# A change to a kernel

A Trainium2 kernel in raw Bass. Each change is traced through the code before it is run; then its result is given, and at the end why.

## The inputs

From the reference program:

~~~python
kernel_name = 'mk_adaln_ffn_d1_seqx_r4_6b18a5'
_drawn_inputs = setup_inputs
def setup_inputs(seed: int=0):
    np.random.seed(seed)
    _w = jnp.asarray
    def _rec_inputs():
        import jax
        import jax.numpy as jnp
        _rk = jax.random.key(seed)
        x = -0.000125 + 0.9999 * jax.random.normal(jax.random.fold_in(_rk, 1), (8, 256, 1024), jnp.float32)
        _lenS = 256 - jax.random.randint(jax.random.fold_in(_rk, 7), (8,), 0, max(1, 256 // 4) + 1, jnp.int32)
        _lenS2 = 256 - jax.random.randint(jax.random.fold_in(_rk, 8), (8,), 0, max(1, 256 // 4) + 1, jnp.int32)
        itok_B_3_7 = jax.random.randint(jax.random.fold_in(_rk, 11), (8,), 3, 8, jnp.int32)
        return (x, itok_B_3_7)
    x, itok_B_3_7 = _rec_inputs()
    def _L0_cond_setup():
        import jax, jax.numpy as jnp
        import numpy as np
        MAX_LORAS, OUT, IN = (8, 1024, 1024)
        B, S = (4, 512)
        key = jax.random.key(seed)
        k1, k2, k3 = jax.random.split(key, 3)
        x = jax.random.normal(k1, (B, S, IN), dtype=jnp.float32)
        weight = jax.random.normal(k2, (MAX_LORAS, OUT, IN), dtype=jnp.float32) * 0.02
        adapter_ids = jax.random.randint(k3, (B,), 0, MAX_LORAS, dtype=jnp.int32)
        return {'x': x, 'weight': weight, 'adapter_ids': adapter_ids}
    _L0_cond_all = _L0_cond_setup()
    _L0_cond_in = {k: v for k, v in _L0_cond_all.items() if k in ('weight',)}
    del _L0_cond_all
    def _L0_ffn_setup():
        import jax, jax.numpy as jnp
        import numpy as np
        NUM_EXPERTS = 4
        HIDDEN = 1024
        RANK = 8
        ALPHA = 8.0
        SCALE = ALPHA / RANK
        key = jax.random.key(seed)
        ks = jax.random.split(key, 6)
        B, T, H, E, R = (4, 1024, HIDDEN, NUM_EXPERTS, RANK)
        x = jax.random.normal(ks[0], (B, T, H), dtype=jnp.float32)
        W_up = jax.random.normal(ks[1], (H, H), dtype=jnp.float32) / np.sqrt(H)
        gate_w = jax.random.normal(ks[2], (E, H), dtype=jnp.float32) / np.sqrt(H)
        expert_bias = jnp.zeros((E,), dtype=jnp.float32)
        lora_A = jax.random.normal(ks[3], (E, R, H), dtype=jnp.float32) / np.sqrt(H)
        lora_B = jax.random.normal(ks[4], (E, H, R), dtype=jnp.float32) * 0.01
        return {'x': x, 'W_up': W_up, 'gate_w': gate_w, 'expert_bias': expert_bias, 'lora_A': lora_A, 'lora_B': lora_B}
    _L0_ffn_all = _L0_ffn_setup()
    _L0_ffn_in = {k: v for k, v in _L0_ffn_all.items() if k in ('W_up', 'gate_w', 'expert_bias', 'lora_A', 'lora_B')}
    del _L0_ffn_all
    return {'x': x, 'itok_B_3_7': itok_B_3_7, 'L0_cond_weight': _L0_cond_in['weight'], 'L0_ffn_W_up': _L0_ffn_in['W_up'], 'L0_ffn_gate_w': _L0_ffn_in['gate_w'], 'L0_ffn_expert_bias': _L0_ffn_in['expert_bias'], 'L0_ffn_lora_A': _L0_ffn_in['lora_A'], 'L0_ffn_lora_B': _L0_ffn_in['lora_B']}
def setup_inputs(seed=0):
    import zlib
    import numpy as np
    out = dict(_drawn_inputs(seed))
    spreads = {'L0_ffn_expert_bias': (0.0, 0.8)}
    factors = {'L0_ffn_gate_w': 4.311, 'L0_ffn_lora_A': 3.694, 'L0_ffn_lora_B': 3.695}
    for name, (base, spread) in spreads.items():
        noise = np.random.default_rng([zlib.crc32(name.encode()), seed]).standard_normal(out[name].shape)
        drawn = base * np.exp(spread * noise) if base else spread * noise
        out[name] = jnp.asarray(drawn.astype(out[name].dtype))
    for name, factor in factors.items():
        out[name] = (out[name] * factor).astype(out[name].dtype)
    return out
~~~

## The kernel

This version passes the check below.

~~~python
from contextlib import ExitStack
import concourse.bass as bass
from concourse import mybir
P = 128
F32 = mybir.dt.float32
F32R = mybir.dt.float32r
ALU = mybir.AluOpType
AX_X = mybir.AxisListType.X
A11, S1, A12, A22, S2, S3, S4 = range(7)
A21 = S1
B11, B21, B22, T1, T2, T3, T4 = range(7)
B12 = T4
def build(nc, xT, x, ids, w, w_up, gl, lora_b, bias, out):
    B, S, H = x.shape
    KC = H // P
    OC = H // P
    T = S // P
    A = w.shape[0] // OC
    E = bias.shape[1]
    ER = lora_b.shape[0]
    R = ER // E
    GL = ER + E
    Q = OC // 2
    HALF = H // 2
    RAWS = 7
    RING = 4
    AHEAD = 3
    HALVES = 2
    HK = KC // HALVES
    QUARTERS = 4
    QK = KC // QUARTERS
    XQ = 4
    XK = KC // XQ
    XD = 2
    XS = KC // XD
    UNITS = 8
    PLAIN = 2
    QUART = HALF // 2
    GATED = (B11, B21, T2, T3)
    GATES = ((B11, 0), (B21, 1), (T2, 1), (T3, 2))
    THIN = (B22, T1, T4)
    PARTS = 7
    SUMS = 5
    STEPS = 9
    WARM = 18
    BLOCKS = B * OC
    assert T == 2 and 4 * ER == P and HALF == 512 and B >= 4 and 2 * GL <= P
    def splits_at(b, c):
        n = b * OC + c + AHEAD
        if c < OC - AHEAD or (b == 1 and c == 5) or (b > PLAIN and c < OC - 1):
            return (n,) if n < BLOCKS else ()
        return ()
    def splits_after(b):
        done = [n for c in range(OC) for n in splits_at(b, c)]
        return range(done[-1] + 1, min((b + 1) * OC + AHEAD, BLOCKS))
    UNIT_AT = {(0, 5): 0, (0, 6): 1, (0, 7): 2}
    UNITS_AFTER = range(3, UNITS)
    parts_before = [4 * min(b, PLAIN) + PARTS * max(b - PLAIN, 0) for b in range(B + 1)]
    rows_before = [4 * min(b, PLAIN) + 11 * max(b - PLAIN, 0) for b in range(B + 1)]
    sums_before = [SUMS * max(b - PLAIN, 0) for b in range(B + 1)]
    gates_before = [2 * min(b, PLAIN) + 4 * max(b - PLAIN, 0) for b in range(B + 1)]
    products_before = [PARTS * max(b - PLAIN, 0) for b in range(B + 1)]
    with ExitStack() as ctx:
        spot = (nc.sbuf_base + 31) // 32 * 32
        def place(shape):
            nonlocal spot
            at, n = spot, 4
            for d in shape[1:]:
                n *= d
            spot += (n + 31) // 32 * 32
            assert spot <= nc.sbuf_top, (spot, nc.sbuf_top)
            return at
        def sb(name, shape, dt=F32):
            return nc.alloc_sbuf_tensor_at(name, shape, dt, offset=place(shape))
        def sb_over(first, second, shape):
            at = place(shape)
            return (nc.alloc_sbuf_tensor_at(first, shape, F32, offset=at),
                    nc.alloc_sbuf_tensor_at(second, shape, F32R, offset=at))
        w_raw, w_lo = sb_over("w_raw", "w_lo", [P, RAWS, KC * P])
        w_hi = sb("w_hi", [P, RING, KC * P], F32R)
        x_at = place([P, 2, KC, S])
        x_raw = nc.alloc_sbuf_tensor_at("x_raw", [P, 2, KC, S], F32, offset=x_at)
        x_hilo = nc.alloc_sbuf_tensor_at("x_hilo", [P, 2, KC, S], F32R, offset=x_at)
        wide_stage, wide_hi = sb_over("wide_stage", "wide_hi", [P, len(GATED), Q, HALF + GL])
        thin_stage, thin_hi = sb_over("thin_stage", "thin_hi", [P, len(THIN), Q, HALF])
        wide_raw, wide_lo = sb_over("wide_raw", "wide_lo", [P, len(GATED), Q, HALF + GL])
        thin_raw, thin_lo = sb_over("thin_raw", "thin_lo", [P, len(THIN), Q, HALF])
        y_at = place([P, PARTS, Q, 2, P])
        y_raw = nc.alloc_sbuf_tensor_at("y_raw", [P, PARTS, Q, 2, P], F32, offset=y_at)
        y_parts = nc.alloc_sbuf_tensor_at("y_parts", [P, PARTS, Q, 2, P], F32R, offset=y_at)
        y_slot = Q * 2 * P * 4
        gl_raw = nc.alloc_sbuf_tensor_at("gl_raw", [P, 3 * Q, GL], F32, offset=y_at + S2 * y_slot)
        lb_raw = nc.alloc_sbuf_tensor_at("lb_raw", [P, H], F32, offset=y_at + S3 * y_slot)
        warm_f = nc.alloc_sbuf_tensor_at("warm_f", [P, 2 * S], F32, offset=y_at + S4 * y_slot)
        warm = nc.alloc_sbuf_tensor_at("warm", [P, 2 * S], F32R, offset=y_at + S4 * y_slot)
        small = sb("small", [P, 2, S])
        rows = sb("rows", [P, T, H])
        lb_parts = sb("lb_parts", [P, H], F32R)
        bias_sb = sb("bias_sb", [P, E])
        rank = sb("rank", [P, E])
        eye_f, eye = sb_over("eye_f", "eye", [P, P])
        g_kept = sb("g_kept", [P, 2, GL])
        zg = sb("zg", [P, T, GL])
        lg = sb("lg", [P, T, E])
        lmax = sb("lmax", [P, T])
        top = sb("top", [P, T, E])
        score = sb("score", [P, T, E])
        smax = sb("smax", [P, T])
        pick = sb("pick", [P, T, E])
        zm = sb("zm", [P, T, ER])
        z_parts = sb("z_parts", [P, T, P], F32R)
        zT = sb("zT", [P, T, P], F32R)
        def bank(name):
            return ctx.enter_context(nc.psum_tensor(name, [P, 512], F32))
        ps_y = [bank(f"ps_y{i}") for i in range(2)]
        def banks(name):
            return ctx.enter_context(nc.psum_tensor(name, [P, 2, 512], F32))
        ps_u, ps_v, ps_p = (banks(f"ps_{n}") for n in ("u", "v", "p"))
        ps_plain = {(0, 0): ps_u, (0, 1): ps_p[:, 0, :], (1, 0): ps_v, (1, 1): ps_p[:, 1, :]}
        def out_cols(ps):
            return ps[:, :, 0:QUART]
        def gate_out(ps):
            return ps[:, 1, QUART:QUART + GL]
        def sem(name):
            return ctx.enter_context(nc.semaphore(name))
        x_raw_in = [sem(f"x_raw_in{d}") for d in range(XD)]
        w_raw_in = [sem(f"w_raw_in{s}") for s in range(RAWS)]
        up_raw_in = [sem(f"up_raw_in{u}") for u in range(UNITS)]
        stage_in = {q: sem(f"stage_in{q}") for q in (T1, T2, T3, T4)}
        rows_in = [sem(f"rows_in{t}") for t in range(T)]
        gl_in = sem("gl_in")
        lb_in = sem("lb_in")
        bias_in = sem("bias_in")
        warm_step = sem("warm_step")
        warm_ready = sem("warm_ready")
        x_hi_ready = sem("x_hi_ready")
        x_ready = sem("x_ready")
        w_hi_ready = sem("w_hi_ready")
        w_ready = sem("w_ready")
        block_done = sem("block_done")
        up_hi_ready = sem("up_hi_ready")
        up_ready = sem("up_ready")
        t_sum = sem("t_sum")
        t_hi_ready = sem("t_hi_ready")
        t_ready = sem("t_ready")
        gl_sum = sem("gl_sum")
        gl_hi_ready = sem("gl_hi_ready")
        gl_ready = sem("gl_ready")
        lb_hi_ready = sem("lb_hi_ready")
        lb_ready = sem("lb_ready")
        eye_step = sem("eye_step")
        eye_ready = sem("eye_ready")
        rank_ready = sem("rank_ready")
        y_small_ready = sem("y_small_ready")
        y_full_ready = sem("y_full_ready")
        y_sum = sem("y_sum")
        y_hi_ready = sem("y_hi_ready")
        y_ready = sem("y_ready")
        product_done = sem("product_done")
        g_step = sem("g_step")
        z_done = sem("z_done")
        z_step = sem("z_step")
        z_parts_ready = sem("z_parts_ready")
        zt_done = sem("zt_done")
        zt_ready = sem("zt_ready")
        out_done = sem("out_done")
        row_step = sem("row_step")
        stored = [sem(f"stored{t}") for t in range(T)]
        block = ctx.enter_context(nc.Block())
        def up_hi(q, ks, cols=slice(0, HALF)):
            return wide_hi[:, GATED.index(q), ks, cols] if q in GATED else thin_hi[:, THIN.index(q), ks, cols]
        def up_stage(q, ks):
            return (wide_stage[:, GATED.index(q), ks, 0:HALF] if q in GATED else thin_stage[:, THIN.index(q), ks, :])
        def up_lo(q, ks, cols=slice(0, HALF)):
            return wide_lo[:, GATED.index(q), ks, cols] if q in GATED else thin_lo[:, THIN.index(q), ks, cols]
        def up_raw(q, ks):
            return wide_raw[:, GATED.index(q), ks, 0:HALF] if q in GATED else thin_raw[:, THIN.index(q), ks, :]
        def gate_hi(q):
            return wide_hi[:, GATED.index(q), :, HALF:HALF + GL]
        def gate_lo(q):
            return wide_lo[:, GATED.index(q), :, HALF:HALF + GL]
        def quarter_of(u):
            r, j, h = u // 4, u // 2 % 2, u % 2
            return ((B11, B12), (B21, B22))[r][h], slice(2 * j, 2 * j + 2), (r, h, j)
        def pair(j):
            return slice(2 * j, 2 * j + 2)
        T_ORDER = (T3, T1, T2, T4)
        def t_count(q, j):
            return 2 * T_ORDER.index(q) + j + 1
        SUM_ORDER = (T3, T2, T1, T4)
        def t_sum_count(q, j):
            return 2 * SUM_ORDER.index(q) + j + 1
        @block.sync
        def _(sp):
            def adapter(b):
                i = sp.value_load(ids[0:1, b:b + 1])
                i = i + (i < 0) * A
                i = i * (i > -1)
                i = i + (i > A - 1) * (A - 1 - i)
                return sp.snap(i, min_val=0, max_val=A - 1)
            def load_w(n, i):
                if n >= RAWS:
                    sp.wait_ge(block_done, n - RAWS + 1)
                sp.dma_start(w_raw[:, n % RAWS, :], w[bass.ds(i * OC + n % OC, 1), :, :].rearrange("a p n -> (a p) n")
                             ).then_inc(w_raw_in[n % RAWS], 16)
            def load_x(b):
                sp.wait_ge(block_done, b * OC)
                for d in range(XD):
                    ks = slice(d * XS, (d + 1) * XS)
                    sp.dma_start(x_raw[:, 1, ks, :], xT[b, :, ks, :]).then_inc(x_raw_in[d], 16)
            def load_unit(u):
                q, ks, (r, h, j) = quarter_of(u)
                sp.dma_start(up_raw(q, ks), w_up[r, h, j, :, :].rearrange("p (i n) -> p i n", i=2)
                             ).then_inc(up_raw_in[u], 16)
            def load_stage(q, r, h):
                for j in range(2):
                    sp.dma_start(up_stage(q, pair(j)), w_up[r, h, j, :, :].rearrange("p (i n) -> p i n", i=2)
                                 ).then_inc(stage_in[q], 16)
            def load_rows(b):
                for t in range(T):
                    if b > 0:
                        sp.wait_ge(stored[t], b * 16)
                    sp.dma_start(rows[:, t, :], x[b, t * P:(t + 1) * P, :]).then_inc(rows_in[t], 16)
            def store_rows(b, t, n):
                sp.wait_ge(row_step, rows_before[b] + n)
                sp.dma_start(out[b, t * P:(t + 1) * P, :], rows[:, t, :]).then_inc(stored[t], 16)
            def store_part(b, t, j, n):
                sp.wait_ge(row_step, rows_before[b] + n)
                part = slice(j * HALF, (j + 1) * HALF)
                sp.dma_start(out[b, t * P:(t + 1) * P, part], rows[:, t, part]).then_inc(stored[t], 16)
            def store_batch(b):
                if b < PLAIN:
                    store_rows(b, 0, 2)
                    store_rows(b, 1, 4)
                else:
                    store_rows(b, 1, 10)
                    store_rows(b, 0, 11)
            def load_blocks(first, stop, i):
                for n in range(first, min(stop, BLOCKS)):
                    if n % OC == 0:
                        i = adapter(n // OC)
                    load_w(n, i)
                return i
            i = adapter(0)
            i = load_blocks(0, 4, i)
            for n in range(4, OC):
                load_unit(n - 4)
                i = load_blocks(n, n + 1, i)
            sp.dma_start(gl_raw[:, 0:2 * Q, :], gl[:, :, :]).then_inc(gl_in, 16)
            for u in range(4, UNITS):
                load_unit(u)
            for k in range(4):
                sp.dma_start(lb_raw[k * ER:(k + 1) * ER, :], lora_b[:, :]).then_inc(lb_in, 16)
            sp.dma_start(bias_sb[:, :], bias[:, :]).then_inc(bias_in, 16)
            i = load_blocks(OC, OC + RAWS - 1, i)
            load_x(1)
            i = load_blocks(OC + RAWS - 1, OC + RAWS, i)
            load_rows(0)
            load_stage(T3, 0, 1)
            load_stage(T1, 1, 1)
            load_stage(T2, 0, 0)
            for b in range(1, B):
                if b == PLAIN:
                    sp.wait_ge(out_done, PLAIN * 4)
                    load_stage(T4, 1, 0)
                store_batch(b - 1)
                first = b * OC + RAWS
                i = load_blocks(first, first + 3, i)
                load_rows(b)
                i = load_blocks(first + 3, first + OC - 1, i)
                if b + 1 < B:
                    load_x(b + 1)
                i = load_blocks(first + OC - 1, first + OC, i)
            store_rows(B - 1, 1, 10)
            store_part(B - 1, 0, 0, 10)
            store_part(B - 1, 0, 1, 11)
            sp.wait_ge(stored[0], (B + 1) * 16)
            sp.wait_ge(stored[1], B * 16)
        @block.gpsimd
        def _(pool):
            pool.memset(eye_f[:, :], 0.0).then_inc(eye_step, 1)
            pool.wait_ge(eye_step, 1)
            pool.affine_select(out=eye_f[:, :], in_=eye_f[:, :], compare_op=ALU.not_equal, fill=1.0,
                               base=0, pattern=[[-1, P]], channel_multiplier=1).then_inc(eye_step, 1)
            for e in range(E):
                pool.memset(rank[:, e:e + 1], float(E - e)).then_inc(rank_ready, 1)
            pool.wait_ge(gl_in, 16)
            pool.tensor_tensor(gl_raw[:, 2 * Q:3 * Q, :], gl_raw[:, Q:2 * Q, :], gl_raw[:, 0:Q, :], ALU.subtract
                               ).then_inc(gl_sum, 1)
        @block.scalar
        def _(act):
            def x_hi(b, q):
                act.wait_ge(x_raw_in[q * XD // XQ], (b + 1) * 16)
                ks = slice(q * XK, (q + 1) * XK)
                act.copy(x_hilo[:, 0, ks, :], x_raw[:, 1, ks, :]).then_inc(x_hi_ready, 1)
            def first_w_hi(q):
                act.wait_ge(w_raw_in[0], 16)
                part = slice(q * QK * P, (q + 1) * QK * P)
                act.copy(w_hi[:, 0, part], w_raw[:, 0, part]).then_inc(w_hi_ready, 1)
            def w_hi_part(n):
                if n >= RING:
                    act.wait_ge(block_done, n - RING + 1)
                act.wait_ge(w_raw_in[n % RAWS], (n // RAWS + 1) * 16)
                for h in range(HALVES):
                    part = slice(h * HK * P, (h + 1) * HK * P)
                    act.copy(w_hi[:, n % RING, part], w_raw[:, n % RAWS, part]
                             ).then_inc(w_hi_ready, QUARTERS // HALVES)
            def unit_hi(u):
                q, ks, _ = quarter_of(u)
                act.wait_ge(up_raw_in[u], 16)
                act.copy(up_hi(q, ks), up_raw(q, ks)).then_inc(up_hi_ready, 1)
            def t_hi(q):
                for j in range(2):
                    act.wait_ge(t_sum, t_sum_count(q, j))
                    act.copy(up_hi(q, pair(j)), up_raw(q, pair(j))).then_inc(t_hi_ready, 1)
            def y_small(b, c):
                act.wait_ge(block_done, b * OC + c + 1)
                act.copy(small[:, c % 2, :], ps_y[c % 2][:, S:2 * S]).then_inc(y_small_ready, 1)
            def y_hi_part(p):
                act.copy(y_parts[:, p, :, 0, :], y_raw[:, p, :, 1, :]).then_inc(y_hi_ready, 1)
            def z_back(b):
                for t in range(T):
                    act.wait_ge(zt_done, b * T + t + 1)
                    act.copy(zT[:, t, :], ps_y[t][:, 0:P]).then_inc(zt_ready, 1)
            def gate_high(n):
                q, m = GATES[n]
                act.copy(gate_hi(q), gl_raw[:, m * Q:(m + 1) * Q, :]).then_inc(gl_hi_ready, 1)
            def constants():
                act.wait_ge(gl_sum, 1)
                gate_high(2)
                gate_high(3)
                act.wait_ge(lb_in, 4 * 16)
                act.copy(lb_parts[:, :], lb_raw[:, :]).then_inc(lb_hi_ready, 1)
                act.wait_ge(eye_step, 2)
                act.copy(eye[:, :], eye_f[:, :]).then_inc(eye_ready, 1)
            def first_product(b):
                for c in range(OC):
                    y_small(b, c)
                    for n in splits_at(b, c):
                        w_hi_part(n)
                    if c == 4:
                        act.wait_ge(y_full_ready, b * OC + Q)
                        y_hi_part(A11)
                        if b < PLAIN:
                            y_hi_part(A21)
                    if c == 5 and b >= PLAIN:
                        act.wait_ge(y_sum, sums_before[b] + 1)
                        y_hi_part(S3)
                    if (b, c) in UNIT_AT:
                        unit_hi(UNIT_AT[b, c])
                    if (b, c) == (0, 5):
                        act.wait_ge(gl_in, 16)
                        gate_high(0)
                        gate_high(1)
                    if (b, c) == (1, 7):
                        t_hi(T3)
                    if (b, c) == (2, 3):
                        t_hi(T2)
                    if (b, c) == (2, 5):
                        t_hi(T4)
            def plain(b):
                if b == 0:
                    unit_hi(UNITS_AFTER[0])
                act.wait_ge(y_full_ready, (b + 1) * OC)
                y_hi_part(A12)
                y_hi_part(A22)
                if b == 0:
                    for u in UNITS_AFTER[1:]:
                        unit_hi(u)
                    constants()
                else:
                    t_hi(T1)
                for q in range(XQ):
                    x_hi(b + 1, q)
                w_hi_part(splits_after(b)[0])
                z_back(b)
                for n in splits_after(b)[1:]:
                    w_hi_part(n)
            def strassen(b):
                act.wait_ge(y_sum, sums_before[b] + 3)
                y_hi_part(S2)
                act.wait_ge(y_full_ready, (b + 1) * OC)
                y_hi_part(A12)
                act.wait_ge(y_sum, sums_before[b] + 5)
                y_hi_part(S1)
                y_hi_part(A22)
                y_hi_part(S4)
                if b + 1 < B:
                    for q in range(XQ):
                        x_hi(b + 1, q)
                z_back(b)
                for n in splits_after(b):
                    w_hi_part(n)
            for d in range(XD):
                ks = slice(d * XS, (d + 1) * XS)
                act.dma_start(x_raw[:, 1, ks, :], xT[0, :, ks, :]).then_inc(x_raw_in[d], 16)
            for q in range(XQ - 1):
                x_hi(0, q)
            for q in range(QUARTERS // 2):
                first_w_hi(q)
            x_hi(0, XQ - 1)
            for q in range(QUARTERS // 2, QUARTERS):
                first_w_hi(q)
            for n in range(1, AHEAD):
                w_hi_part(n)
            for b in range(B):
                first_product(b)
                if b < PLAIN:
                    plain(b)
                else:
                    strassen(b)
        @block.vector
        def _(dve):
            def x_lo(b, q):
                dve.wait_ge(x_hi_ready, b * XQ + q + 1)
                ks = slice(q * XK, (q + 1) * XK)
                dve.tensor_tensor(x_hilo[:, 1, ks, :], x_raw[:, 1, ks, :], x_hilo[:, 0, ks, :].bitcast(F32),
                                  ALU.subtract).then_inc(x_ready, 1)
            def first_w_lo(q):
                dve.wait_ge(w_hi_ready, q + 1)
                part = slice(q * QK * P, (q + 1) * QK * P)
                dve.tensor_tensor(w_lo[:, 0, part], w_raw[:, 0, part], w_hi[:, 0, part].bitcast(F32),
                                  ALU.subtract).then_inc(w_ready, 1)
            def w_lo_part(n):
                for h in range(HALVES):
                    dve.wait_ge(w_hi_ready, n * QUARTERS + (h + 1) * (QUARTERS // HALVES))
                    part = slice(h * HK * P, (h + 1) * HK * P)
                    dve.tensor_tensor(w_lo[:, n % RAWS, part], w_raw[:, n % RAWS, part],
                                      w_hi[:, n % RING, part].bitcast(F32), ALU.subtract
                                      ).then_inc(w_ready, QUARTERS // HALVES)
            def unit_lo(u):
                q, ks, _ = quarter_of(u)
                dve.wait_ge(up_hi_ready, u + 1)
                dve.tensor_tensor(up_lo(q, ks), up_raw(q, ks), up_hi(q, ks).bitcast(F32),
                                  ALU.subtract).then_inc(up_ready, 1)
            def t_raw(q, j):
                ks = pair(j)
                if q == T3:
                    dve.wait_ge(stage_in[T1], 32)
                    dve.wait_ge(stage_in[T3], 32)
                    ins = dve.tensor_tensor(up_raw(T3, ks), up_stage(T1, ks), up_stage(T3, ks),
                                            ALU.subtract)
                elif q == T2:
                    dve.wait_ge(stage_in[T2], 32)
                    dve.wait_ge(t_sum, t_sum_count(T3, j))
                    ins = dve.tensor_tensor(up_raw(T2, ks), up_raw(T3, ks), up_stage(T2, ks),
                                            ALU.add)
                elif q == T1:
                    dve.wait_ge(t_sum, t_sum_count(T2, j))
                    ins = dve.tensor_tensor(up_raw(T1, ks), up_stage(T1, ks), up_raw(T2, ks),
                                            ALU.subtract)
                else:
                    dve.wait_ge(stage_in[T4], 32)
                    ins = dve.tensor_tensor(up_raw(T4, ks), up_stage(T4, ks), up_raw(T2, ks),
                                            ALU.subtract)
                ins.then_inc(t_sum, 1)
            def t_lo(q, j):
                dve.wait_ge(t_hi_ready, t_count(q, j))
                dve.tensor_tensor(up_lo(q, pair(j)), up_raw(q, pair(j)),
                                  up_hi(q, pair(j)).bitcast(F32), ALU.subtract).then_inc(t_ready, 1)
            def gate_low(n):
                q, m = GATES[n]
                dve.wait_ge(gl_hi_ready, n + 1)
                dve.tensor_tensor(gate_lo(q), gl_raw[:, m * Q:(m + 1) * Q, :], gate_hi(q).bitcast(F32),
                                  ALU.subtract).then_inc(gl_ready, 1)
            def lora_b_lo():
                dve.wait_ge(lb_hi_ready, 1)
                dve.tensor_tensor(lb_parts[2 * ER:P, :], lb_raw[2 * ER:P, :], lb_parts[2 * ER:P, :].bitcast(F32),
                                  ALU.subtract).then_inc(lb_ready, 1)
            def y_full(b, c):
                p = A11 if c < Q else A12
                dve.wait_ge(y_small_ready, b * OC + c + 1)
                dve.tensor_tensor(y_raw[:, p:p + 2, c % Q, 1, :],
                                  ps_y[c % 2][:, 0:S].rearrange("p (t n) -> p t n", t=T),
                                  small[:, c % 2, :].rearrange("p (t n) -> p t n", t=T), ALU.add
                                  ).then_inc(y_full_ready, 1)
            def y_add(to, a, c, op, ks=slice(0, Q)):
                dve.tensor_tensor(y_raw[:, to, ks, 1, :], y_raw[:, a, ks, 1, :], y_raw[:, c, ks, 1, :], op
                                  ).then_inc(y_sum, 1)
            def y_lo_part(b, n, p):
                dve.wait_ge(y_hi_ready, parts_before[b] + n)
                dve.tensor_tensor(y_parts[:, p, :, 1, :], y_raw[:, p, :, 1, :], y_parts[:, p, :, 0, :].bitcast(F32),
                                  ALU.subtract).then_inc(y_ready, 1)
            def add_row(b, t, j, ps, after=0):
                part = slice(j * HALF, (j + 1) * HALF)
                if after:
                    dve.wait_ge(row_step, rows_before[b] + after)
                row = rows[:, t, part].rearrange("p (h n) -> p h n", h=2)
                dve.tensor_tensor(row, ps, row, ALU.add).then_inc(row_step, 1)
            def choose(b):
                def link(i, ins):
                    ins.then_inc(z_step, 1)
                    dve.wait_ge(z_step, b * (STEPS - 1) + i)
                if b == 0:
                    dve.wait_ge(bias_in, 16)
                    dve.wait_ge(rank_ready, E)
                wide = [P, T, E]
                link(1, dve.tensor_tensor(lg[:, :, :], zg[:, :, ER:GL], bias_sb[:, :].unsqueeze(1).to_broadcast(wide),
                                          ALU.add))
                link(2, dve.reduce_max(lmax[:, :], lg[:, :, :], AX_X))
                link(3, dve.tensor_tensor(top[:, :, :], lg[:, :, :], lmax[:, :].unsqueeze(2).to_broadcast(wide),
                                          ALU.is_ge))
                link(4, dve.tensor_tensor(score[:, :, :], top[:, :, :], rank[:, :].unsqueeze(1).to_broadcast(wide),
                                          ALU.mult))
                link(5, dve.reduce_max(smax[:, :], score[:, :, :], AX_X))
                link(6, dve.tensor_tensor(pick[:, :, :], score[:, :, :], smax[:, :].unsqueeze(2).to_broadcast(wide),
                                          ALU.is_equal))
                for t in range(T):
                    ins = dve.tensor_tensor(zm[:, t, :].rearrange("p (e r) -> p e r", r=R),
                                            zg[:, t, 0:ER].rearrange("p (e r) -> p e r", r=R),
                                            pick[:, t, :].unsqueeze(2).to_broadcast([P, E, R]), ALU.mult)
                link(7, ins)
                quads = z_parts[:, :, :].rearrange("p t (k j n) -> p t k j n", k=2, j=2)
                for t in range(T):
                    twice = zm[:, t, :].unsqueeze(1).to_broadcast([P, 2, ER])
                    ins = dve.tensor_copy(quads[:, t, :, 0, :], twice)
                link(8, ins)
                for t in range(T):
                    twice = zm[:, t, :].unsqueeze(1).to_broadcast([P, 2, ER])
                    dve.tensor_tensor(quads[:, t, :, 1, :], twice, quads[:, t, :, 0, :].bitcast(F32), ALU.subtract
                                      ).then_inc(z_parts_ready, 1)
            def first_product(b):
                for c in range(OC):
                    if c == OC - 1 and b >= PLAIN:
                        dve.wait_ge(y_full_ready, b * OC + c)
                        y_add(S2, A22, S3, ALU.subtract, slice(0, Q - 1))
                    y_full(b, c)
                    if c == 3 and b >= PLAIN:
                        dve.wait_ge(y_full_ready, b * OC + Q)
                        y_add(S3, A11, A21, ALU.subtract)
                        dve.wait_ge(y_sum, sums_before[b] + 1)
                    for n in splits_at(b, c):
                        w_lo_part(n)
                    if c == 4:
                        y_lo_part(b, 1, A11)
                        if b < PLAIN:
                            y_lo_part(b, 2, A21)
                    if (b, c) == (0, 6):
                        gate_low(0)
                        gate_low(1)
                    if (b, c) in UNIT_AT:
                        unit_lo(UNIT_AT[b, c])
                    if b == 1 and c >= 4:
                        t_raw((T3, T2)[(c - 4) // 2], c % 2)
                    if b == PLAIN and c in (2, 3):
                        t_raw(T4, c - 2)
                    if b == PLAIN and c in (4, 5):
                        if c == 4:
                            dve.wait_ge(t_sum, t_sum_count(T4, 1))
                        t_lo(T2, c - 4)
                    if b == PLAIN and c == 6:
                        t_lo(T4, 0)
            def plain(b):
                if b == 0:
                    unit_lo(UNITS_AFTER[0])
                y_lo_part(b, 3, A12)
                y_lo_part(b, 4, A22)
                if b == 0:
                    for u in UNITS_AFTER[1:]:
                        unit_lo(u)
                    gate_low(2)
                    gate_low(3)
                    lora_b_lo()
                else:
                    for j in range(2):
                        t_raw(T1, j)
                    for j in range(2):
                        t_lo(T3, j)
                    for j in range(2):
                        t_lo(T1, j)
                for q in range(XQ):
                    x_lo(b + 1, q)
                dve.wait_ge(z_done, b + 1)
                dve.tensor_copy(zg[:, 0, :], gate_out(ps_u)).then_inc(g_step, 1)
                dve.tensor_copy(zg[:, 1, :], gate_out(ps_v)).then_inc(g_step, 1)
                dve.wait_ge(g_step, gates_before[b] + 2)
                choose(b)
                for n in splits_after(b):
                    w_lo_part(n)
                for i, (t, j) in enumerate(((0, 0), (0, 1), (1, 0), (1, 1))):
                    dve.wait_ge(rows_in[t], (b + 1) * 16)
                    dve.wait_ge(out_done, b * 4 + i + 1)
                    add_row(b, t, j, out_cols(ps_plain[t, j]) if j == 0 else
                            ps_plain[t, j].rearrange("p (h n) -> p h n", h=2))
            def strassen(b):
                dve.wait_ge(y_full_ready, (b + 1) * OC)
                y_add(S2, A22, S3, ALU.subtract, slice(Q - 1, Q))
                dve.wait_ge(y_sum, sums_before[b] + 3)
                y_lo_part(b, 2, S3)
                y_add(S4, A12, S2, ALU.subtract)
                y_add(S1, A21, A22, ALU.add)
                dve.wait_ge(y_sum, sums_before[b] + 5)
                y_lo_part(b, 3, S2)
                dve.wait_ge(rows_in[0], (b + 1) * 16)
                dve.wait_ge(product_done, products_before[b] + 1)
                dve.tensor_copy(g_kept[:, 0, :], gate_out(ps_u)).then_inc(g_step, 1)
                add_row(b, 0, 0, out_cols(ps_u))
                y_lo_part(b, 4, A12)
                y_lo_part(b, 5, S1)
                y_lo_part(b, 6, A22)
                y_lo_part(b, 7, S4)
                dve.wait_ge(rows_in[1], (b + 1) * 16)
                dve.wait_ge(product_done, products_before[b] + 2)
                dve.tensor_copy(g_kept[:, 1, :], gate_out(ps_v)).then_inc(g_step, 1)
                add_row(b, 1, 1, out_cols(ps_v))
                add_row(b, 1, 0, out_cols(ps_v))
                if b == PLAIN:
                    t_lo(T4, 1)
                dve.wait_ge(product_done, products_before[b] + 3)
                dve.wait_ge(g_step, gates_before[b] + 2)
                dve.tensor_tensor(zg[:, 1, :], gate_out(ps_u), g_kept[:, 1, :], ALU.add).then_inc(g_step, 1)
                add_row(b, 1, 0, out_cols(ps_u), after=3)
                add_row(b, 1, 1, out_cols(ps_u), after=2)
                add_row(b, 0, 1, out_cols(ps_u))
                if b + 1 < B:
                    x_lo(b + 1, 0)
                dve.wait_ge(product_done, products_before[b] + 4)
                dve.tensor_tensor(zg[:, 0, :], gate_out(ps_p), g_kept[:, 0, :], ALU.add).then_inc(g_step, 1)
                dve.wait_ge(g_step, gates_before[b] + 4)
                choose(b)
                if b + 1 < B:
                    x_lo(b + 1, 1)
                dve.wait_ge(product_done, products_before[b] + 5)
                add_row(b, 1, 1, ps_u[:, 0, :].rearrange("p (h n) -> p h n", h=2), after=5)
                if b + 1 < B:
                    x_lo(b + 1, 2)
                    x_lo(b + 1, 3)
                for n in splits_after(b):
                    w_lo_part(n)
                lora_before = PLAIN * 4 + (b - PLAIN) * 4
                dve.wait_ge(out_done, lora_before + 1)
                add_row(b, 1, 1, ps_y[1][:, :].rearrange("p (h n) -> p h n", h=2), after=7)
                dve.wait_ge(out_done, lora_before + 2)
                add_row(b, 0, 0, out_cols(ps_p), after=1)
                dve.wait_ge(out_done, lora_before + 3)
                add_row(b, 1, 0, ps_v[:, 0, :].rearrange("p (h n) -> p h n", h=2), after=4)
                dve.wait_ge(out_done, lora_before + 4)
                dve.wait_ge(product_done, products_before[b] + 7)
                add_row(b, 0, 1, ps_u[:, 0, :].rearrange("p (h n) -> p h n", h=2), after=6)
            dve.memset(warm_f[:, :], 0.0).then_inc(warm_step, 1)
            dve.wait_ge(warm_step, 1)
            dve.tensor_copy(warm[:, :], warm_f[:, :]).then_inc(warm_ready, 1)
            for q in range(XQ - 1):
                x_lo(0, q)
            for q in range(QUARTERS // 2):
                first_w_lo(q)
            x_lo(0, XQ - 1)
            for q in range(QUARTERS // 2, QUARTERS):
                first_w_lo(q)
            for n in range(1, AHEAD):
                w_lo_part(n)
            for b in range(B):
                first_product(b)
                if b < PLAIN:
                    plain(b)
                else:
                    strassen(b)
        @block.tensor
        def _(pe):
            def warm_up():
                pe.wait_ge(warm_ready, 1)
                for _ in range(WARM):
                    pe.matmul(ps_y[0][:, :], warm[:, 0:P], warm[:, :], start=True, stop=True)
            def first_product(b):
                for c in range(OC):
                    n = b * OC + c
                    if n >= 2:
                        pe.wait_ge(y_full_ready, n - 1)
                    if c == 1 and b > PLAIN:
                        pe.wait_ge(row_step, rows_before[b] - 3)
                    for k in range(KC):
                        if n == 0 and k % QK == 0:
                            pe.wait_ge(w_ready, k // QK + 1)
                        elif k % HK == 0:
                            pe.wait_ge(w_ready, n * QUARTERS + (k // HK + 1) * (QUARTERS // HALVES))
                        if c == 0 and k % XK == 0:
                            pe.wait_ge(x_ready, b * XQ + k // XK + 1)
                        if k % 2 == 0:
                            for i in (k, k + 1):
                                pe.matmul(ps_y[c % 2][:, :], w_hi[:, n % RING, i * P:(i + 1) * P], x_hilo[:, :, i, :],
                                          start=(i == 0), stop=False)
                            for i in (k, k + 1):
                                last = pe.matmul(ps_y[c % 2][:, S:2 * S], w_lo[:, n % RAWS, i * P:(i + 1) * P],
                                                 x_hilo[:, 0, i, :], start=False, stop=(i == KC - 1))
                    last.then_inc(block_done, 1)
            def quarter_wide(ps, p, q, k, start, stop, gated):
                for n, (y, up) in enumerate(((0, up_hi), (0, up_lo), (1, up_hi))):
                    for h in range(2):
                        end = (h + 1) * QUART + (GL if h == 1 and gated else 0)
                        last = pe.matmul(ps[:, h, 0:end - h * QUART], y_parts[:, p, k, y, :],
                                         up(q, k, slice(h * QUART, end)), start=start and n == 0,
                                         stop=stop and n == 2, skip_group_check=True)
                return last
            def quarter(ps, p, q, k, start, stop):
                pe.matmul(ps, y_parts[:, p, k, 0, :], up_hi(q, k), start=start, stop=False,
                          skip_group_check=True)
                pe.matmul(ps, y_parts[:, p, k, 0, :], up_lo(q, k), start=False, stop=False,
                          skip_group_check=True)
                return pe.matmul(ps, y_parts[:, p, k, 1, :], up_hi(q, k), start=False, stop=stop,
                                 skip_group_check=True)
            def transpose_z(b):
                for t in range(T):
                    pe.wait_ge(z_parts_ready, b * T + t + 1)
                    pe.matmul(ps_y[t][:, 0:P], z_parts[:, t, :], eye[:, :], start=True, stop=True
                              ).then_inc(zt_done, 1)
            def add_lora(b, t, j, ps, start=False):
                pe.wait_ge(zt_ready, b * T + t + 1)
                pe.matmul(ps, zT[:, t, :], lb_parts[:, j * HALF:(j + 1) * HALF],
                          start=start, stop=True, skip_group_check=True).then_inc(out_done, 1)
            def add_lora_wide(b, t, j, ps):
                pe.wait_ge(zt_ready, b * T + t + 1)
                for h in range(2):
                    first = j * HALF + h * QUART
                    last = pe.matmul(ps[:, h, 0:QUART], zT[:, t, :], lb_parts[:, first:first + QUART],
                                     start=False, stop=True, skip_group_check=True)
                last.then_inc(out_done, 1)
            def plain(b):
                def term(t, j, c):
                    left = ((A11, A12), (A21, A22))[t][c // Q]
                    right = ((B11, B12), (B21, B22))[c // Q][j]
                    if j == 0:
                        return quarter_wide(ps_plain[t, j], left, right, c % Q, c == 0, False, True)
                    return quarter(ps_plain[t, j], left, right, c % Q, c == 0, False)
                if b == 0:
                    pe.wait_ge(gl_ready, 2)
                for c in range(OC):
                    if b == 0 and c % 2 == 0:
                        pe.wait_ge(up_ready, c + 2)
                    if c == 0:
                        pe.wait_ge(y_ready, parts_before[b] + 2)
                    if c == Q:
                        pe.wait_ge(y_ready, parts_before[b] + 4)
                    term(0, 1, c)
                    term(0, 0, c)
                    last = term(1, 0, c)
                last.then_inc(z_done, 1)
                if b == 0:
                    pe.wait_ge(eye_ready, 1)
                    pe.wait_ge(lb_ready, 1)
                for c in range(OC):
                    if c == Q + 2:
                        transpose_z(b)
                    term(1, 1, c)
                add_lora_wide(b, 0, 0, ps_plain[0, 0])
                add_lora(b, 0, 1, ps_plain[0, 1])
                add_lora_wide(b, 1, 0, ps_plain[1, 0])
                add_lora(b, 1, 1, ps_plain[1, 1])
            def product(b, n, ps, p, q, start):
                for k in range(Q):
                    last = quarter_wide(ps, p, q, k, start and k == 0, False, True)
                last.then_inc(product_done, 1)
            def product_thin(b, n, ps, p, q, start):
                for k in range(Q):
                    last = quarter(ps, p, q, k, start and k == 0, False)
                    if n == 6 and k == 1:
                        transpose_z(b)
                last.then_inc(product_done, 1)
            def strassen(b):
                y_before = parts_before[b]
                rows_done = rows_before[b]
                first = b == PLAIN
                if first:
                    pe.wait_ge(row_step, rows_done)
                    pe.wait_ge(gl_ready, len(GATES))
                pe.wait_ge(y_ready, y_before + 1)
                product(b, 1, ps_u, A11, B11, True)
                pe.wait_ge(y_ready, y_before + 2)
                if first:
                    pe.wait_ge(t_ready, t_count(T3, 1))
                product(b, 2, ps_v, S3, T3, True)
                pe.wait_ge(y_ready, y_before + 3)
                pe.wait_ge(row_step, rows_done + 1)
                if first:
                    pe.wait_ge(t_ready, t_count(T2, 1))
                product(b, 3, ps_u, S2, T2, False)
                pe.wait_ge(y_ready, y_before + 4)
                product(b, 4, ps_p, A12, B21, True)
                pe.wait_ge(y_ready, y_before + 5)
                pe.wait_ge(row_step, rows_done + 6)
                product_thin(b, 5, ps_u[:, 0, :], S1, T1, True)
                if first:
                    pe.wait_ge(t_ready, t_count(T4, 1))
                pe.wait_ge(row_step, rows_done + 3)
                pe.wait_ge(y_ready, y_before + 6)
                product_thin(b, 6, ps_v[:, 0, :], A22, T4, True)
                pe.wait_ge(zt_ready, b * T + 2)
                add_lora(b, 1, 1, ps_y[1][:, :], True)
                add_lora_wide(b, 0, 0, ps_p)
                add_lora(b, 1, 0, ps_v[:, 0, :])
                pe.wait_ge(row_step, rows_done + 7)
                add_lora(b, 0, 1, ps_u[:, 0, :])
                pe.wait_ge(y_ready, y_before + 7)
                product_thin(b, 7, ps_u[:, 0, :], S4, B22, False)
            warm_up()
            for b in range(B):
                first_product(b)
                if b < PLAIN:
                    plain(b)
                else:
                    strassen(b)
def kernel(x, itok_B_3_7, L0_cond_weight, L0_ffn_W_up, L0_ffn_gate_w, L0_ffn_expert_bias, L0_ffn_lora_A,
           L0_ffn_lora_B):
    import numpy as np
    import concourse.bacc as bacc
    from concourse.bass_utils import run_bass_kernel_spmd
    x, ids, w, w_up, gate_w, bias, lora_a, lora_b = (np.asarray(a) for a in (
        x, itok_B_3_7, L0_cond_weight, L0_ffn_W_up, L0_ffn_gate_w, L0_ffn_expert_bias, L0_ffn_lora_A,
        L0_ffn_lora_B))
    B, S, H = x.shape
    A = w.shape[0]
    E, R, _ = lora_a.shape
    C = H // P
    arrays = {
        "xT": x.reshape(B, S, C, P).transpose(0, 3, 2, 1),
        "x": x,
        "ids": ids.reshape(1, B),
        "w": w.reshape(A, C, P, C, P).transpose(0, 1, 4, 3, 2).reshape(A * C, P, H),
        "w_up": w_up.T.reshape(2, 2, 2, P, 2, H // 2).transpose(0, 4, 1, 3, 2, 5).reshape(2, 2, 2, P, H),
        "gl": np.concatenate([lora_a.reshape(E * R, H), gate_w]).T.reshape(C, P, E * R + E).transpose(1, 0, 2),
        "lora_b": lora_b.transpose(0, 2, 1).reshape(E * R, H),
        "bias": np.broadcast_to(bias, (P, E)),
    }
    arrays = {k: np.ascontiguousarray(a) for k, a in arrays.items()}
    nc = bacc.Bacc("TRN2", target_bir_lowering=False, num_devices=1, dynamic_dma_scratch_size=1024)
    args = {k: nc.dram_tensor(f"{k}_dram", a.shape, mybir.dt.from_np(a.dtype), kind="ExternalInput").ap()
            for k, a in arrays.items()}
    out = nc.dram_tensor("out_dram", x.shape, F32, kind="ExternalOutput").ap()
    build(nc, *args.values(), out)
    r = run_bass_kernel_spmd(nc, [{f"{k}_dram": a for k, a in arrays.items()}], core_ids=[0])
    return r.results[0]["out_dram"]
~~~

## The check

Each version is built for the chip and then run in the instruction-level simulator with its race detector on. The run must end, and the outputs must be finite and agree with the reference within bounds. A version can fail by a data race, a semaphore race, a deadlock, NaN or inf, wrong values, a read of memory that it has not written, or a refusal by the build. The simulator fills memory that was never written with NaN and refuses most reads of bytes that still belong to an earlier tile.

## Change 1, to the kernel above

~~~diff
--- before.py
+++ after.py
@@ -228,6 +228,10 @@
                 sp.wait_ge(row_step, rows_before[b] + n)
                 part = slice(j * HALF, (j + 1) * HALF)
                 sp.dma_start(out[b, t * P:(t + 1) * P, part], rows[:, t, part]).then_inc(stored[t], 16)
+            def store_quarter(b, t, j, n):
+                sp.wait_ge(row_step, rows_before[b] + n)
+                part = slice(j * QUART, (j + 1) * QUART)
+                sp.dma_start(out[b, t * P:(t + 1) * P, part], rows[:, t, part]).then_inc(stored[t], 16)
             def store_batch(b):
                 if b < PLAIN:
                     store_rows(b, 0, 2)
@@ -273,8 +277,9 @@
                 i = load_blocks(first + OC - 1, first + OC, i)
             store_rows(B - 1, 1, 10)
             store_part(B - 1, 0, 0, 10)
-            store_part(B - 1, 0, 1, 11)
-            sp.wait_ge(stored[0], (B + 1) * 16)
+            store_quarter(B - 1, 0, 2, 11)
+            store_quarter(B - 1, 0, 3, 12)
+            sp.wait_ge(stored[0], (B + 2) * 16)
             sp.wait_ge(stored[1], B * 16)
         @block.gpsimd
         def _(pool):
@@ -635,8 +640,16 @@
                 dve.wait_ge(out_done, lora_before + 3)
                 add_row(b, 1, 0, ps_v[:, 0, :].rearrange("p (h n) -> p h n", h=2), after=4)
                 dve.wait_ge(out_done, lora_before + 4)
-                dve.wait_ge(product_done, products_before[b] + 7)
-                add_row(b, 0, 1, ps_u[:, 0, :].rearrange("p (h n) -> p h n", h=2), after=6)
+                if b < B - 1:
+                    dve.wait_ge(product_done, products_before[b] + 7)
+                    add_row(b, 0, 1, ps_u[:, 0, :].rearrange("p (h n) -> p h n", h=2), after=6)
+                else:
+                    dve.wait_ge(row_step, rows_before[b] + 6)
+                    for h in range(2):
+                        dve.wait_ge(product_done, products_before[b] + 7 + h)
+                        part = slice(HALF + h * QUART, HALF + (h + 1) * QUART)
+                        dve.tensor_tensor(rows[:, 0, part], ps_u[:, 0, h * QUART:(h + 1) * QUART], rows[:, 0, part],
+                                          ALU.add).then_inc(row_step, 1)
             dve.memset(warm_f[:, :], 0.0).then_inc(warm_step, 1)
             dve.wait_ge(warm_step, 1)
             dve.tensor_copy(warm[:, :], warm_f[:, :]).then_inc(warm_ready, 1)
@@ -755,6 +768,15 @@
                     if n == 6 and k == 1:
                         transpose_z(b)
                 last.then_inc(product_done, 1)
+            def product_last(ps, p, q):
+                for k in range(Q - 1):
+                    quarter(ps, p, q, k, False, False)
+                for h in range(2):
+                    cols = slice(h * QUART, (h + 1) * QUART)
+                    for n, (y, up) in enumerate(((0, up_hi), (0, up_lo), (1, up_hi))):
+                        last = pe.matmul(ps[:, cols], y_parts[:, p, Q - 1, y, :], up(q, Q - 1, cols), start=False,
+                                         stop=n == 2, skip_group_check=True)
+                    last.then_inc(product_done, 1)
             def strassen(b):
                 y_before = parts_before[b]
                 rows_done = rows_before[b]
@@ -790,7 +812,10 @@
                 pe.wait_ge(row_step, rows_done + 7)
                 add_lora(b, 0, 1, ps_u[:, 0, :])
                 pe.wait_ge(y_ready, y_before + 7)
-                product_thin(b, 7, ps_u[:, 0, :], S4, B22, False)
+                if b < B - 1:
+                    product_thin(b, 7, ps_u[:, 0, :], S4, B22, False)
+                else:
+                    product_last(ps_u[:, 0, :], S4, B22)
             warm_up()
             for b in range(B):
                 first_product(b)
~~~

### Trace

1. The hunks, in order.
 - `store_quarter` on SP: waits on `row_step`, sends a 256-column part of `rows[:, t]` to `out`, increments `stored[t]`.
 - SP tail: the second half-row store of row tile 0 becomes two quarters (j = 2 at count 11, j = 3 at count 12). The final `stored[0]` wait becomes `(B + 2) * 16`.
 - DVE tail of `strassen`: in the last batch, the single add from `ps_u[:, 0, :]` becomes two 256-column adds, gated by `product_done` +7 and +8.
 - `product_last` on PE: three full k steps into bank 0 of `ps_u`, then the last k in two column halves, each with its own `product_done` increment.
 - The call site in PE `strassen` selects it for b = B - 1.

2. Shapes: H = 1024, HALF = 512, QUART = 256, Q = 4, B = 8, PLAIN = 2. `store_quarter` with j = 2 covers columns 512:768 and j = 3 covers 768:1024. The DVE parts for h = 0 and 1 are `HALF + h * QUART`, the same ranges. Together with `store_part(B - 1, 0, 0, 10)` on 0:512, the row is complete.

3. Do the `row_step` counts agree? The DVE adds in `strassen` are (0,0)=1, (1,1)=2, (1,0)=3, (1,0)=4, (1,1)=5, (0,1)=6, (1,1)=7, (1,1)=8, (0,0)=9, (1,0)=10. The new pair gives 11 and 12. `rows_before[7]` = 8 + 11*5 = 63, so the quarters wait for 74 and 75, met by exactly those adds. No later batch uses `rows_before[8]` in a wait, so the extra increment shifts nothing. `store_part(.., 0, 0, 10)` still waits for 73, after add 9.

4. Does the first new add read finished row data? The previous writer of `rows[:, 0, 512:1024]` is add 6. The new line `dve.wait_ge(row_step, rows_before[b] + 6)` waits for 69, as `after=6` did. The second add touches other columns than the first, so it needs no wait on 11. The h = 0 store reads 512:768 while DVE may write 768:1024; those bytes are disjoint.

5. `stored[0]`: batches 0 to 6 give 7 stores, and the tail gives 3. That is 10 stores, or 160, and `(B + 2) * 16` = 160. The wait asks for the full total, so early engine completions cannot meet it before all have landed. `stored[1]` has 8 stores, 128 = `B * 16`. The intermediate waits in `load_rows` stop at b = 7 with 112, before any tail store is issued on SP. This closes.

6. `product_done`: `products_before[7]` = 35. Products 1 to 6 bring it to 41, and the two new increments to 42 and 43. DVE waits for 35 + 7 + h, so 42 and 43. All increments come from PE, whose matmuls complete in program order by the Trainium skill's TensorE page, so each value has one meaning. There is no missing increment and no cycle: PE needs `row_step` +7 and `y_ready` +7 before this product, both produced by DVE before the tail waits.

7. Arithmetic of `product_last`: k = 0, 1, 2 use `quarter` for high*high, high*low and low*high over 512 columns. For k = 3 the same three terms run on 0:256 and then 256:512, using `up_hi(q, 3, cols)` on thin B22. Every term appears once per column. `start=False` everywhere keeps the sum that product 5 began with `start=True` over the whole bank. `transpose_z` is only tied to n == 6, so leaving `product_thin` for n = 7 drops nothing. Operands are float32r in SBUF with fp32 output in PSUM; B22 high and low were filled by units 6 and 7. `stop` is set at each half's last term. The values would be right if both engines had clean access.

8. Could the first DVE read meet PE in the same bank? `ps_u` is `[P, 2, 512]` fp32, so index 0 is one 2 KiB bank; columns 0:256 are bytes 0 to 1023 and 256:512 are bytes 1024 to 2047 of it. All 128 partitions, thus all four quadrants, are touched by both engines.

9. Following the schedule at b = 7: PE finishes the third h = 0 matmul and raises `product_done` to 42. The next PE instructions are the three h = 1 matmuls, `pe.matmul(ps[:, cols], ...)` with cols 256:512. Nothing stands between them and the h = 0 group: `product_last` has no wait. DVE is released at 42 by `dve.wait_ge(product_done, products_before[b] + 7 + h)` with h = 0, and reads `ps_u[:, 0, 0:256]`. Its earlier gates, `out_done` for the fourth LoRA matmul and `row_step` 69, were met before the k loop ended. So PE writes bank 0 while DVE reads bank 0, with no semaphore ordering the pair.

10. Does column disjointness clear it? The Trainium skill's PSUM page says the guard must be by bank and quadrant, not by address: TensorE writing and VectorE reading one bank × quadrant at once raises `PSUM_COLLISION`, disjoint columns included, and colliding reads return wrong data. Only the value 43 orders the h = 1 writes before DVE, and the first read does not wait for it.

11. Is there such an overlap already elsewhere? The old line waited for +7 after the whole of product 7, in the last batch with no PE work following. Other reads, such as `add_row(b, 0, 1, out_cols(ps_u))` after product 3, are kept from the next writer by `pe.wait_ge(row_step, rows_done + 6)`. During product 6 into `ps_v`, DVE reads `ps_u`, another bank pair. In `plain`, the first add reads `ps_u` after `out_done` 1 while PE writes `ps_p` or `ps_v`. The new pair is therefore a new kind of access here.

12. Weighing: counts, columns, final waits and arithmetic all close, and no hang or uninitialised read appears. The remaining fault is the unordered PE write of `ps_u` bank 0, columns 256:512, against the DVE read of the same bank, columns 0:256. Three 256-column matmuls follow the releasing increment immediately, so overlap is expected and not merely possible. The forecast is a reported race through the PSUM bank; the doubt is whether the detector judges by bank or by bytes, since by bytes the halves are disjoint.

Verdict before the run: it fails with a data race (chance of passing: 24 in 100).

### Result

The version failed with a data race.

~~~text
PsumBankConflict: PSUM bank conflict (core 0): DVE READ(ps_u) and the earlier PE WRITE(ps_u) both use PSUM bank 2, partitions 0-31, and nothing orders them: the earlier instruction is PE instruction #2183 and engine DVE is only synchronized with PE instructions through #2180.
Prior Instruction I-5188 :  PE Matmult out=[dt.float32@ps_u_set+256:[[1024, 128], [1, 256]]] in=[dt.float32r@thin_hi_57_set+1792:[[6144, 128], [1, 256]], dt.float32r@y_parts_63_set+7040:[[7168, 128], [1, 128]]] start_tensor_calc=False stop_tensor_calc=True tile_size=(128, 128) tile_position=(0, 0)  update:S[product_done]++1
Current Instruction I-2635 : DVE TensorTensor wait:S[product_done]>=42 out=[dt.float32@rows_69_set+512:[[2048, 128], [1, 256]]] in=[dt.float32@ps_u_set:[[1024, 128], [1, 256]], dt.float32@rows_69_set+512:[[2048, 128], [1, 256]]] op=AluOpType.add  update:S[row_step]++1
~~~

## Trying a fix

Steps 8 to 10 found this. In the message, the DVE add released by `product_done` 42 reads bank 2 of `ps_u`, while PE instruction #2183, the h = 1 matmul writing `ps_u` from column 256, is unordered because DVE is synchronized only through #2180.

~~~diff
--- before.py
+++ after.py
@@ -645,10 +645,11 @@
                     add_row(b, 0, 1, ps_u[:, 0, :].rearrange("p (h n) -> p h n", h=2), after=6)
                 else:
-                    dve.wait_ge(row_step, rows_before[b] + 6)
-                    for h in range(2):
-                        dve.wait_ge(product_done, products_before[b] + 7 + h)
-                        part = slice(HALF + h * QUART, HALF + (h + 1) * QUART)
-                        dve.tensor_tensor(rows[:, 0, part], ps_u[:, 0, h * QUART:(h + 1) * QUART], rows[:, 0, part],
-                                          ALU.add).then_inc(row_step, 1)
+                    dve.wait_ge(product_done, products_before[b] + 7)
+                    add_row(b, 0, 1, ps_u[:, 0, :].rearrange("p (h n) -> p h n", h=2), after=6)
+                    dve.wait_ge(product_done, products_before[b] + 8)
+                    dve.wait_ge(row_step, rows_before[b] + 11)
+                    part = slice(HALF + QUART, H)
+                    dve.tensor_tensor(rows[:, 0, part], ps_v[:, 1, 0:QUART], rows[:, 0, part],
+                                      ALU.add).then_inc(row_step, 1)
             dve.memset(warm_f[:, :], 0.0).then_inc(warm_step, 1)
             dve.wait_ge(warm_step, 1)
@@ -774,7 +775,8 @@
                 for h in range(2):
                     cols = slice(h * QUART, (h + 1) * QUART)
+                    to = ps[:, cols] if h == 0 else ps_v[:, 1, 0:QUART]
                     for n, (y, up) in enumerate(((0, up_hi), (0, up_lo), (1, up_hi))):
-                        last = pe.matmul(ps[:, cols], y_parts[:, p, Q - 1, y, :], up(q, Q - 1, cols), start=False,
-                                         stop=n == 2, skip_group_check=True)
+                        last = pe.matmul(to, y_parts[:, p, Q - 1, y, :], up(q, Q - 1, cols),
+                                         start=h == 1 and n == 0, stop=n == 2, skip_group_check=True)
                     last.then_inc(product_done, 1)
             def strassen(b):
~~~

The h = 1 matmuls now fill bank 1 of `ps_v`, whose readers PE has passed by `row_step` +7, so the first add reads `ps_u` bank 0 with no later writer. That add supplies all but the last k step of columns 768:1024; the second waits for counts +8 and +11 and adds the rest. Counts 74 and 75 still gate the quarter stores. The small risk is the fresh accumulation group in `ps_v` or a bank reader missed. Chance of passing: 93 in 100.

The patched version passed the check.

The run confirms that the split across two banks closes the conflict with right values; the patched version was not run on a chip. The message's bank 2 is a bank number of the whole PSUM, not the "bank 2 of `ps_u`" written above; within `ps_u` it is index 0. The patch cures the fault: PE writes `ps_v` bank 1 while DVE reads `ps_u` bank 0, so the overlap and both quarter stores stay. It gives up the narrow first add, which covers 512 columns again, and columns 768:1024 are added twice. No other printed line needs mending.

## Why change 1 failed

The rule that decides the case comes from the Trainium skill's PSUM page: accesses by two engines must be ordered by bank and quadrant, not by address. Before the change, the single wait for `product_done` +7 protected these lines, because that increment came from the last matmul into the bank. By that page a chip is exposed too: `PSUM_COLLISION` and wrong data in the colliding read (not run).

The trace in hindsight. Steps 8 to 10 decided it: same bank, three unguarded PE matmuls after value 42, disjoint columns no defence.

Step 7 is false in "B22 high and low were filled by units 6 and 7". `quarter_of` gives B22 for r = 1, h = 1, so units 5 and 7; unit 6 is B21 with j = 1. The conclusion that B22 is filled stands.

The other counts recompute: `rows_before[7]` = 63, `products_before[7]` = 35, `stored[0]` = 160. The patched version keeps all three, and its two last adds still bring `row_step` to 74 and 75.

The result settles step 12's doubt: the checker judges by bank, not by bytes. The patched version passed, so the check found no second fault behind this one.

To carry over. When a PSUM result is split so that one engine reads the first part while TensorE finishes the next, check that the parts lie in different banks (or quadrants). Disjoint columns of one bank still need a semaphore ordering the later matmuls against the read.
